# A change to a kernel

A Trainium2 kernel in raw Bass. Each change is traced through the code before it is run; then its result is given, and at the end why.

## The inputs

From the reference program:

~~~python
kernel_name = 'mk_gnn_ffn_d2_gnn_r32_d12b84'
~~~

The reference program's inputs, by name, type and shape:

~~~text
x: float32 [3125, 256]
src: int32 [50000]
dst: int32 [50000]
edge_type_8: int32 [50000]
L0_gnn_weight: float32 [8, 256, 256]
L0_gnn_gamma: float32 [256]
L0_gnn_beta: float32 [256]
L0_ffn_W_fx: float32 [256, 512]
L0_ffn_b_fx: float32 [512]
L0_ffn_W_x: float32 [256, 512]
L0_ffn_b_x: float32 [512]
L0_ffn_W_slice: float32 [64, 64]
L0_ffn_b_slice: float32 [64]
L0_ffn_W_q: float32 [64, 64]
L0_ffn_W_k: float32 [64, 64]
L0_ffn_W_v: float32 [64, 64]
L0_ffn_W_out: float32 [512, 256]
L0_ffn_b_out: float32 [256]
L0_ffn_temperature: float32 [1, 8, 1, 1]
L1_gnn_Wl1: float32 [256, 256]
L1_gnn_bl1: float32 [256]
L1_gnn_Wr1: float32 [256, 256]
L1_gnn_Wl2: float32 [256, 256]
L1_gnn_bl2: float32 [256]
L1_gnn_Wr2: float32 [256, 256]
L1_gnn_Wl3: float32 [256, 256]
L1_gnn_bl3: float32 [256]
L1_gnn_Wr3: float32 [256, 256]
L1_ffn_gate_w: float32 [256, 16]
L1_ffn_gate_b: float32 [16]
L1_ffn_w1: float32 [16, 256, 512]
L1_ffn_b1: float32 [16, 512]
L1_ffn_w2: float32 [16, 512, 256]
L1_ffn_b2: float32 [16, 256]
L1_ffn_gamma: float32 [256]
L1_ffn_beta: float32 [256]
~~~

## The kernel

This version passes the check below. Parts that the changes do not touch are left out, as marked.

~~~python
from contextlib import ExitStack, contextmanager
import concourse.bass as bass
from concourse import mybir
FP32 = mybir.dt.float32
I32 = mybir.dt.int32
U32 = mybir.dt.uint32
ALU = mybir.AluOpType
ACT = mybir.ActivationFunctionType
AX = mybir.AxisListType.X
P = 128
D = 256
KD = D // P
N = 3125
T = -(-N // P)
LAST = N - (T - 1) * P
NP = T * P
E = 50000
R = 8
EC = -(-E // P)
EK = -(-EC // P)
EP, EF = 125, 400
RING = 16
GROUP = RING // 2
PAIRS = -(-(EC + T - 1) // RING) * RING
ROUNDS = PAIRS // RING
HEADS, HD = 8, 64
INNER = HEADS * HD
HP = INNER // P
SCALE = HD ** -0.5
LAYERS = 3
# ... lines 31 to 33 left out
ETILES = (N * TOPK + X16 * (P - 1)) // P
EPS = 1e-5
NOWHERE = -1.0e6
class Chain:
    def __init__(self, eng, sem):
        self.eng, self.sem, self.n, self.shift = eng, sem, 0, 0
# ... lines 40 to 48 left out
    def loop(self, start, end, per):
        before, at = self.shift, self.n
        with self.eng.Fori(start, end) as i:
            self.shift = (i - start) * per + before
            yield i
            assert self.n - at == per, (self.n - at, per)
        self.shift, self.n = before, at + per * (end - start)
def node_tiles(eng, body, chain=None, per=0):
    body(0, 0, 0)
    body(1, 0, 1)
    loop = chain.loop(1, T // 2, 2 * per) if chain else eng.Fori(1, T // 2)
    with loop as i:
        body(2 * i, i, 0)
        body(2 * i + 1, i, 1)
    body(T - 1, T // 2, 0)
def first_use(t):
    return isinstance(t, int) and t < 2
def gnn_ffn_moe_program(nc, A, out):
    ctx = ExitStack()
    sems = {}
    def sem(name):
        if name not in sems:
            sems[name] = ctx.enter_context(nc.semaphore(name))
        return sems[name]
    def sb(name, shape, dt=FP32):
        return ctx.enter_context(nc.sbuf_tensor(name, shape, dt))
    with ctx:
        projected = nc.dram_tensor("projected", (NP * R, D), FP32)
        nodes = nc.dram_tensor("nodes", (NP, D), FP32)
# ... lines 78 to 82 left out
        acc = sb("acc", [P, (T + 1) * (D + 1)])
        accv = acc[:, :].rearrange("p (t d) -> p t d", d=D + 1)
        sw = sb("sw", [P, T * INNER])
        swv = sw[:, :].rearrange("p (t d) -> p t d", d=INNER)
        rows = sb("rows", [P, RING, D + 1])
        ident = sb("ident", [P, P])
        before = sb("before", [P, P])
        ones = sb("ones", [P, P])
        inv_n = sb("inv_n", [P, P])
        iota = sb("iota", [P, PAIRS + 2])
        pidx = sb("pidx", [P, EK])
        eps = sb("eps", [P, 1])
        onehot = sb("onehot", [P, 4, P])
        pair_dst = sb("pair_dst", [P, PAIRS + 2])
        pair_row0 = sb("pair_row0", [P, PAIRS], I32)
        pair_row = sb("pair_row", [P, PAIRS], I32)
# ... lines 99 to 104 stand in the diff
        hT = sb("hT", [P, 2, 4, P])
        wide = sb("wide", [P, 8, D])
        gamma_b, beta_b, bout_b, gf_b, bf_b = (wide[:, j, :] for j in range(5))
        bl_b = wide[:, 5:8, :]
        col = sb("col", [P, 4, D])
        w_fx = sb("w_fx", [P, KD, INNER])
        w_out = sb("w_out", [HD, HEADS, D])
        wc = sb("wc", [P, KD, INNER])
        bc = sb("bc", [P, INNER])
        sage_w = sb("sage_w", [P, LAYERS * 4, D])
        gate_w = sb("gate_w", [P, KD, X16])
        smalls = sb("smalls", [P, 640])
        small_i = sb("small_i", [P, 6, 32], I32)
        small_f = sb("small_f", [P, 10, 32])
        flag = sb("flag", [P, 1], I32)
# ... lines 120 to 135 left out
        def carve(tile, start, shape, dt=FP32):
            n = 1
            for s in shape[1:]:
                n *= s
            v = tile[0:shape[0], start:start + n]
            return (v.bitcast(dt) if dt != FP32 else v), start + n
# ... lines 142 to 186 left out
        tnT, a = carve(acc, a, [P, KD * INNER])
        tnT = tnT.rearrange("p (k n) -> p k n", k=KD)
        norm_row, a = carve(acc, a, [1, INNER])
        slice_t, a = carve(acc, a, [HD, INNER])
        q_t, a = carve(acc, a, [HD, INNER])
        k_t, a = carve(acc, a, [HD, INNER])
        v_s, a = carve(acc, a, [HD, INNER])
        attn, a = carve(acc, a, [HD, INNER])
        attn_t, o_t = q_t, k_t
        mid, a = carve(acc, a, [P, HP * D])
        mid = mid.rearrange("p (g d) -> p g d", g=HP)
        b_fx, a = carve(acc, a, [1, INNER])
        odd = wc[0:HD, :, :].rearrange("p k n -> p (k n)").rearrange("p (g d) -> p g d", g=HP)
        assert a <= (T + 1) * (D + 1), a
        sw_stage, a = carve(acc, 0, [P, 2 * INNER])
# ... lines 202 to 215 stand in the diff
        w2 = w2.rearrange("p (s k d) -> p s k d", s=2, k=KF)
        hidden, a = carve(sw, a, [P, 2 * KF * P])
# ... lines 218 to 235 left out
        ent_row, a = carve(sw, a, [P, ENTRIES], I32)
        ent_row2, a = carve(sw, a, [P, ENTRIES], I32)
        ent_tok, a = carve(sw, a, [P, ENTRIES], I32)
# ... lines 239 to 246 left out
        tile_xi, a = carve(sw, a, [P, ETILES], I32)
        slot_tok, a = carve(sw, a, [P, ETILES], I32)
        assert a <= T * INNER, a
        ps = [ctx.enter_context(nc.psum_tensor(f"bank{j}", [P, 512], FP32)) for j in range(8)]
# ... lines 251 to 257 stand in the diff
        @block.sync
        def _(sp):
# ... lines 260 to 308 left out
            table = projected.ap().rearrange("(t p r) d -> t p (r d)", p=P, r=R)
            def store_projected(t, use, slot):
                sp.wait_ge(sem("proj_copied"), t + 1)
                sp.dma_start(table[bass.ds(t, 1), :, :].rearrange("a p n -> p (a n)"), proj[:, slot, :])\
                    .then_inc(sem(f"proj_stored{slot}"), 16)
            node_tiles(sp, store_projected)
# ... lines 315 to 318 left out
            sp.wait_ge(sem("h_ready"), 2 * T)
            sp.dma_start(b_fx, A["L0_ffn_b_fx"].unsqueeze(0)).then_inc(sem("b_fx_in"), 16)
# ... lines 321 to 331 stand in the diff
            sp.dma_start(slots.ap().rearrange("(p c) a -> p (c a)", p=P), slot_tok)\
                .then_inc(sem("slots_cleared"), 16)
            for j in range(RING):
                sp.wait_ge(sem(f"rows_in{j}"), scattered(j))
# ... lines 336 to 338 left out
            def load_expert(c, use, slot):
                e = sp.value_load(tile_xi[0:1, bass.ds(c, 1)], min_val=0, max_val=X16 - 1)
                if not first_use(c):
# ... lines 342 to 372 left out
        def _(pool):
# ... lines 374 to 387 left out
            def stage(t, slot, out_, tile, ready, used):
                if ready:
                    pool.wait_ge(*ready)
                if not first_use(t):
                    pool.wait_ge(*used)
                pool.nop(nofuse=True)
                pool.tensor_copy(out_, tile[:, bass.ds(t, 1), 0:out_.shape[1]].rearrange("p a n -> p (a n)"))\
                    .then_inc(sem("tile_staged"), 1)
            node_tiles(pool, lambda t, use, slot: stage(
                t, slot, h_stage1[:, slot, :], h, (sem("h_ready"), t + 1), (sem("transposed"), t - 1)))
            pool.wait_ge(sem("flag_ready"), 1)
            late = pool.value_load(flag[0:1, 0:1], min_val=0, max_val=E)
            with pool.If(late > 0):
# ... lines 401 to 408 left out
                with pool.Fori(0, EF) as c:
# ... lines 410 to 414 left out
                    pool.indirect_dma_start(out=in_order.ap(), out_offset=bass.IndirectOffsetOnAxis(ap=fone_idx, axis=0),
                                            in_=fone_pay, in_offset=None).then_inc(sem("f_moved"), 16)
# ... lines 417 to 427 left out
            pool.memset(onehot[:, 0, 0:1], 0.0).then_inc(sem("edges_ready"), 1)
            pool.wait_ge(sem("edges_ready"), 1)
# ... lines 430 to 437 stand in the diff
                    pool.nop(nofuse=True)
                    pool.tensor_copy(staged[:, g, :], index[:, bass.ds(t, GROUP)]).then_inc(sem("staged"), 1)
# ... lines 440 to 459 stand in the diff
                pool.wait_ge(sem("sw_ready"), t + 1)
                pool.nop(nofuse=True)
# ... lines 462 to 467 left out
            with pool.Fori(1, T // 2) as i:
# ... lines 469 to 473 left out
            keep_weights(T - 1, 0)
            pool.wait_ge(sem("sw_kept"), T)
# ... lines 476 to 493 stand in the diff
            pool.memset(slot_tok, 0).then_inc(sem("slots_set"), 1)
            pool.wait_ge(sem("toks"), 1)
            pool.wait_ge(sem("places"), 1)
            pool.wait_ge(sem("slots_cleared"), 16)
            def scatter(j0, m, parts, g, before_):
                for k in before_:
                    pool.wait_ge(*k)
                pool.nop(nofuse=True)
                pool.tensor_copy(staged[0:parts, g, 0:m], ent_row[0:parts, bass.ds(j0, m)])\
                    .then_inc(sem("staged"), 1)
                pool.tensor_copy(staged_tok[0:parts, g, 0:m], ent_tok[0:parts, bass.ds(j0, m)])\
                    .then_inc(sem("staged"), 1)
            def send(g, m, parts):
                for k in range(m):
                    pool.indirect_dma_start(
                        out=slots.ap(), out_offset=bass.IndirectOffsetOnAxis(ap=staged[0:parts, g, k:k + 1], axis=0),
                        in_=staged_tok[0:parts, g, k:k + 1], in_offset=None,
                    ).then_inc(sem(f"rows_in{g * GROUP + k}"), 16)
            for g in range(2):
                scatter(g * GROUP, GROUP, P, g, ())
                n += 2
                pool.wait_ge(sem("staged"), n)
                send(g, GROUP, P)
            with pool.Fori(1, 3) as i:
                for g in range(2):
                    scatter(i * RING + g * GROUP, GROUP, P, g,
                            [(sem(f"rows_in{g * GROUP + k}"), 16 * i + edge_rows) for k in range(GROUP)])
                    pool.wait_ge(sem("staged"), (i - 1) * 4 + (n + 2 * g + 2))
                    pool.nop(nofuse=True)
                    send(g, GROUP, P)
            n += 8
            scatter(3 * RING, TOPK, LAST, 0, [(sem(f"rows_in{k}"), edge_rows + 48) for k in range(GROUP)])
            n += 2
# ... lines 527 to 533 stand in the diff
            n += 2 * (ETILES // RING)
            pool.wait_ge(sem("y_stored0"), 16 * (ETILES // 2))
            pool.wait_ge(sem("y_stored1"), 16 * (ETILES // 2))
            pool.wait_ge(sem("x_used"), ETILES)
            gathers(0, expert_rows.ap(), ent_posi, "combined", 0, [n])
            with pool.Fori(1, 3) as i:
                gathers(i, expert_rows.ap(), ent_posi, "combined", 0, [n + i * 2])
            n += 6
            pool.wait_ge(sem("combined"), 2 * RING + GROUP)
            pool.tensor_copy(staged[:, 0, 0:TOPK], ent_posi[:, 3 * RING:3 * RING + TOPK]).then_inc(sem("staged"), 1)
            pool.wait_ge(sem("staged"), n + 1)
            for k in range(TOPK):
                pool.indirect_dma_start(
                    out=rows[:, k, 0:D], out_offset=None, in_=expert_rows.ap(),
                    in_offset=bass.IndirectOffsetOnAxis(ap=staged[:, 0, k:k + 1], axis=0),
                ).then_inc(sem(f"rows_in{k}"), 16)
        @block.scalar
        def _(act):
# ... lines 552 to 556 left out
            def project(t, use, slot):
# ... lines 558 to 560 left out
                act.copy(hT[:, slot, 0:KD, :], ps[slot][:, 0:D].rearrange("p (k n) -> p k n", k=KD))\
                    .then_inc(sem("hT_ready"), 1)
                if not first_use(t):
                    act.wait_ge(sem(f"proj_stored{slot}"), 16 * use)
                for j in range(4):
                    act.wait_ge(sem("p_mm"), t * 4 + (j + 1))
                    ins = act.copy(proj[:, slot, j * 512:(j + 1) * 512], ps[2 + j][:, :])
# ... lines 568 to 571 left out
            node_tiles(act, project)
            for m in range(6):
                act.wait_ge(sem("sage_tp"), m + 1)
                act.copy(sage_w[:, 2 * m:2 * m + 2, :], ps[m % 2][:, :].rearrange("p (k n) -> p k n", k=KD))\
                    .then_inc(sem("sage_done"), 1)
            for k in range(KD):
# ... lines 578 to 583 stand in the diff
            act.activation(col[:, 0, :], ps[5][:, 0:D], ACT.Sqrt, bias=eps[:, 0:1]).then_inc(sem("bn_sd"), 1)
            root(1)
            def scores(t, use, slot):
                act.wait_ge(sem("transposed"), t + (SCORES + 1))
                act.copy(hT[:, slot, 0:KD, :], ps[slot][:, 0:D].rearrange("p (k n) -> p k n", k=KD))\
                    .then_inc(sem("hT_ready"), 1)
                act.wait_ge(sem("l_shifted"), t + 1)
                v = swv[:, bass.ds(t, 1), :].rearrange("p a n -> p (a n)")
                act.activation(v, v, ACT.Exp).then_inc(sem("l_exp"), 1)
            node_tiles(act, scores)
            for k in range(KD):
                act.wait_ge(sem("tn_tp"), k + 1)
                act.copy(tnT[:, k, :], ps[k][:, :]).then_inc(sem("s_evac"), 1)
            act.wait_ge(sem("tn_tp"), 3)
            act.copy(norm_row, ps[2][0:1, :]).then_inc(sem("s_evac"), 1)
            act.wait_ge(sem("st_mm"), 1)
            act.copy(slice_t, ps[3][0:HD, :]).then_inc(sem("s_evac"), 1)
            for j, tile in enumerate((q_t, k_t, v_s)):
                act.wait_ge(sem("qkv_mm"), j + 1)
                act.copy(tile, ps[j][0:HD, :]).then_inc(sem("s_evac"), 1)
            act.wait_ge(sem("attn_shifted"), 1)
            act.activation(attn, attn, ACT.Exp, scale=SCALE).then_inc(sem("attn_exp"), 1)
            act.wait_ge(sem("attn_tp"), 1)
            act.copy(attn_t, ps[4][0:HD, :]).then_inc(sem("s_evac"), 1)
            act.wait_ge(sem("o_mm"), 1)
            act.copy(o_t, ps[5][0:HD, :]).then_inc(sem("s_evac"), 1)
            for g in range(HP):
                act.wait_ge(sem("m_mm"), g + 1)
                act.copy(mid[0:HD, g, :], ps[g][0:HD, 0:D]).then_inc(sem("mid_even"), 1)
                ins = act.copy(odd[:, g, :], ps[g][0:HD, D:2 * D])
# ... lines 614 to 616 left out
            def spread(t, use, slot):
                act.wait_ge(sem("transposed"), t + (SPREAD + 1))
                act.copy(hT[:, slot, :, :], ps[slot][:, :].rearrange("p (k n) -> p k n", k=4))\
# ... lines 620 to 634 stand in the diff
                act.copy(hT[:, slot, 0:KD, :], ps[slot][:, 0:D].rearrange("p (k n) -> p k n", k=KD))\
                    .then_inc(sem("hT_ready"), 1)
            node_tiles(act, gate_tile)
            act.wait_ge(sem("gate_diff"), 1)
            act.activation(gate_t[:, 1, :], gate_t[:, 0, :], ACT.Exp).then_inc(sem("gate_exp"), 1)
            def x_copy(c, slot):
                act.wait_ge(sem("x_used"), c + 1)
                act.copy(hT[:, slot, 0:KD, :], ps[slot][:, 0:D].rearrange("p (k n) -> p k n", k=KD))\
                    .then_inc(sem("hT_ready"), 1)
            def expert_act(c, slot, last=False):
                if not last:
# ... lines 646 to 652 left out
            with act.Fori(0, ETILES // 2 - 1) as i:
# ... lines 654 to 656 left out
            expert_act(ETILES - 1, 1, last=True)
            root(4)
        @block.tensor
        def _(pe):
            pe.wait_ge(sem("ident_ready"), 1)
            pe.wait_ge(sem("const"), 6)
            pe.wait_ge(sem("cum_ready"), 1)
            pe.matmul(ps[6][:, 0:T + 2], ones[0:EP, :], cum, start=True, stop=True).then_inc(sem("tot_mm"), 1)
# ... lines 665 to 672 stand in the diff
            pe.wait_ge(sem("w_rel_in"), 32)
            def project(t, use, slot):
                if not (isinstance(t, int) and t == T - 1):
                    transpose_h(t + 1, 1 - slot, h_stage1, 0)
                pe.wait_ge(sem("hT_ready"), t + 1)
                for j in range(4):
                    if not (isinstance(t, int) and t == 0):
                        pe.wait_ge(sem("p_evac"), t * 4 + (j - 3))
                    for k in range(KD):
                        ins = pe.matmul(ps[2 + j][:, :], hT[:, slot, k, :], w_rel_mm[:, k, j * 512:(j + 1) * 512],
# ... lines 683 to 685 left out
            node_tiles(pe, project)
# ... lines 687 to 713 left out
            for w in range(2):
                for k in range(EK):
# ... lines 716 to 723 stand in the diff
                        pe.wait_ge(sem("pair_added"), t - 3)
                    pe.wait_ge(sem(f"rows_in{k}"), r * (16 * ROUNDS) + (i * 16 + 16))
                    pe.matmul(ps[4 + k % 4][:, 0:D + 1], onehot[:, k % 4, :], rows[:, k, :],
                              start=True, stop=True).then_inc(sem("pair_done"), 1)
            def gather_edges(r):
                pair_sums(0, r, isinstance(r, int))
                with pe.Fori(1, ROUNDS) as i:
                    pair_sums(i, r, False)
            pe.wait_ge(sem("pair_tables"), 1)
            gather_edges(0)
            pe.wait_ge(sem("pair_added"), PAIRS)
            def column_mean(bank, v, done, last):
                pe.matmul(bank, inv_n[:, :], v[:, 0, 0:D], start=True, stop=False)
                with pe.Fori(1, T - 1) as t:
                    pe.matmul(bank, inv_n[:, :], tile_of(v, t)[:, 0:D], start=False, stop=False)
                pe.matmul(bank, inv_n[0:last, :], v[0:last, T - 1, 0:D], start=False, stop=True)\
                    .then_inc(sem(done), 1)
# ... lines 741 to 752 left out
            def scores(t, use, slot):
                if not (isinstance(t, int) and t == T - 1):
                    transpose_h(t + 1, 1 - slot, h_stage2, SCORES)
                pe.wait_ge(sem("hT_ready"), t + (SCORES + 1))
# ... lines 757 to 823 left out
            def transpose_sw(t, slot):
                pe.wait_ge(sem("tile_staged"), t + (SPREAD + 1))
                for g in range(HP):
                    ins = pe.transpose(ps[slot][:, g * P:(g + 1) * P], sw_stage[:, slot, g * P:(g + 1) * P],
                                       ident[:, :])
                ins.then_inc(sem("transposed"), 1)
            def spread(t, use, slot):
                if not (isinstance(t, int) and t == T - 1):
                    transpose_sw(t + 1, 1 - slot)
                pe.wait_ge(sem("hT_ready"), t + (SPREAD + 1))
                if not first_use(t):
                    pe.wait_ge(sem("o_added"), t - 1)
                for g in range(HP):
                    ins = pe.matmul(ps[4 + slot][:, 0:D], hT[:, slot, g, :], mid[:, g, :],
                                    start=g == 0, stop=g == HP - 1)
# ... lines 839 to 875 stand in the diff
            pe.matmul(ps[6][:, 32:32 + X16], before[:, :], counts, start=True, stop=True)\
                .then_inc(sem("counts_mm"), 1)
            def transpose_tokens(c, use, k16, slot):
                pe.wait_ge(sem(f"rows_in{k16}"), scattered(k16) + 16 + use * 16)
                for k in range(KD):
                    ins = pe.transpose(ps[slot][:, k * P:(k + 1) * P], rows[:, k16, k * P:(k + 1) * P], ident[:, :])
                ins.then_inc(sem("x_used"), 1)
            def expert(c, use, j, last=False):
                slot = j % 2
                pe.wait_ge(sem(f"expert_in{slot}"), use * (64 * RING // 2) + 64 * (j // 2 + 1))
                pe.wait_ge(sem("hT_ready"), c + (EXPERTS + 1))
                for f in range(KF):
                    for k in range(KD):
                        ins = pe.matmul(hid_bank(slot, f), w1[:, slot, k, f * P:(f + 1) * P],
                                        hT[:, slot, k, :], start=k == 0, stop=k == KD - 1)
# ... lines 891 to 907 left out
            use = ETILES // RING - 1
# ... lines 909 to 911 left out
        def _(dve):
            link = Chain(dve, sem("link"))
            dve.wait_ge(sem("const"), 6)
            link(dve.tensor_scalar(before[:, :], iota[:, 0:P], pidx[:, 0:1], None, ALU.is_gt))
            dve.tensor_scalar(ident[:, :], iota[:, 0:P], pidx[:, 0:1], None, ALU.is_equal).then_inc(sem("ident_ready"), 1)
# ... lines 917 to 929 left out
            def normalise(src, dst, k):
# ... lines 931 to 946 left out
                with dve.Fori(0, T) as t:
                    dve.tensor_scalar(dst[:, bass.ds(t, 1), 0:D].rearrange("p a n -> p (a n)"),
                                      src[:, bass.ds(t, 1), 0:D].rearrange("p a n -> p (a n)"),
                                      mv[:, bass.ds(t, 1), 0:1].rearrange("p a n -> p (a n)"),
                                      nrm[:, 2, bass.ds(t, 1)], ALU.subtract, ALU.mult).then_inc(sem("h_ready"), 1)
                dve.wait_ge(sem("h_ready"), (k + 1) * T)
# ... lines 953 to 994 left out
            first, last_, seg = (small_i[:, j, 0:T + 1] for j in range(3))
# ... lines 996 to 1049 left out
            dve.sem_inc(sem("pair_tables"), 1)
            def build_onehot(t, base, k):
                dve.tensor_scalar(onehot[:, k % 4, :], iota[:, 0:P], pair_dst[:, bass.ds(t, 1)], None, ALU.is_equal)\
                    .then_inc(sem("onehot_ready"), 1)
            def add_pairs(i, r, first):
                for k in range(RING):
                    t = i * RING + k
                    g = r * PAIRS + t
                    build_onehot(t + 2, 0, k + 2)
                    b = dve.value_load(pair_tile[0:1, bass.ds(t, 1)], min_val=0, max_val=T)
                    if not (first and k == 0):
                        dve.wait_ge(sem("pair_added"), g)
                    dve.wait_ge(sem("pair_done"), g + 1)
                    v = accv[:, bass.ds(b, 1), :].rearrange("p a n -> p (a n)")
                    dve.tensor_tensor(v, v, ps[4 + k % 4][:, 0:D + 1], ALU.add).then_inc(sem("pair_added"), 1)
            def gather_edges(r):
                link(dve.memset(acc[:, :], 0.0))
                for k in range(2):
                    build_onehot(k, 0, k)
                add_pairs(0, r, isinstance(r, int))
                with dve.Fori(1, ROUNDS) as i:
                    add_pairs(i, r, False)
            gather_edges(0)
            dve.wait_ge(sem("pair_added"), PAIRS)
# ... lines 1074 to 1099 left out
            def weights_tile(t, use, slot):
# ... lines 1101 to 1110 left out
                dve.tensor_tensor(sw_stage[:, slot, :].rearrange("p (a n) -> p a n", a=HEADS), v3,
                                  rs.unsqueeze(2).to_broadcast([P, HEADS, HD]), ALU.mult).then_inc(sem("sw_ready"), 1)
# ... lines 1113 to 1144 left out
            link(dve.tensor_tensor(av, av, rs.unsqueeze(2).to_broadcast([HD, HEADS, HD]), ALU.mult))
            dve.sem_inc(sem("attn_ready"), 1)
            def add_spread(t, use, slot):
# ... lines 1148 to 1150 left out
            node_tiles(dve, add_spread)
            dve.wait_ge(sem("o_added"), T)
# ... lines 1153 to 1206 stand in the diff
                                   gb_b.unsqueeze(1).to_broadcast([P, T, X16]), ALU.add))
            for t in range(T):
# ... lines 1209 to 1216 left out
            link.mark(dve.tensor_scalar(hs[:, 8:9], pidx[:, 0:1], float(LAST), 99.0, ALU.is_ge, ALU.mult))
            link(dve.tensor_copy(ent3, at8[:, :, 0:TOPK]))
            link(dve.tensor_scalar(ent3[:, T - 1, :], ent3[:, T - 1, :], hs[:, 8:9], None, ALU.add))
            with link.loop(0, X16, 1) as e:
# ... lines 1221 to 1256 left out
            def copy_y(c, use, slot):
                dve.wait_ge(sem("y_done"), c + 1)
                if not first_use(c):
                    dve.wait_ge(sem(f"y_stored{slot}"), 16 * use)
# ... lines 1261 to 1266 left out
            def combine(i, n):
                for k in range(n):
# ... lines 1269 to 1272 left out
                    dve.wait_ge(sem(f"rows_in{k}"), scattered(k) + 16 * (ETILES // RING) + (i * 16 + 16))
# ... lines 1274 to 1309 left out
~~~

## The check

Each version is built for the chip and then run in the instruction-level simulator with its race detector on. The run must end, and the outputs must be finite and agree with the reference within bounds. A version can fail by a data race, a semaphore race, a deadlock, NaN or inf, wrong values, a read of memory that it has not written, or a refusal by the build. The simulator fills memory that was never written with NaN and refuses most reads of bytes that still belong to an earlier tile.

## Change 1, to the kernel above

~~~diff
--- before.py
+++ after.py
@@ -99,6 +99,7 @@
         pair_tile = sb("pair_tile", [P, PAIRS], I32)
         staged = sb("staged", [P, 2, GROUP], I32)
         staged_tok = sb("staged_tok", [P, 2, GROUP], I32)
+        pair_index = sb("pair_index", [P, 2, GROUP], I32)
         bst = sb("bst", [P, T, 6])
         mv = sb("mv", [P, T, 2])
         nrm = sb("nrm", [P, 4, T])
@@ -202,14 +203,23 @@
         sw_stage = sw_stage.rearrange("p (s n) -> p s n", s=2)
         h_stage2, a = carve(acc, a, [P, 2 * D])
         h_stage2 = h_stage2.rearrange("p (s d) -> p s d", s=2)
-        stage4, a = carve(sw, 0, [P, 2 * 4 * P])
-        stage4 = stage4.rearrange("p (s n) -> p s n", s=2)
+        h_stage3, a = carve(sw, 0, [P, 2 * D])
+        h_stage3 = h_stage3.rearrange("p (s d) -> p s d", s=2)
         elu_v, a = carve(sw, a, [P, 2 * D])
         elu_v = elu_v.rearrange("p (s d) -> p s d", s=2)
         elu_n, a = carve(sw, a, [P, 2 * D])
         elu_n = elu_n.rearrange("p (s d) -> p s d", s=2)
         elu_e, a = carve(sw, a, [P, 2 * D])
         elu_e = elu_e.rearrange("p (s d) -> p s d", s=2)
+        elu_p, a = carve(sw, a, [P, 2 * D])
+        elu_p = elu_p.rearrange("p (s d) -> p s d", s=2)
+        layers_end = a
+        z_out, a = carve(sw, a, [P, 2 * D])
+        z_out = z_out.rearrange("p (s d) -> p s d", s=2)
+        root_part, a = carve(sw, a, [P, T * D])
+        root_part = root_part.rearrange("p (t d) -> p t d", t=T)
+        assert a <= T * INNER, a
+        a = layers_end
         w1, a = carve(sw, a, [P, 2 * KD * FF])
         w1 = w1.rearrange("p (s k f) -> p s k f", s=2, k=KD)
         w2, a = carve(sw, a, [P, 2 * KF * D])
@@ -251,7 +261,7 @@
         edge_rows = 16 * ROUNDS * (LAYERS + 1)
         def scattered(k):
             return edge_rows + 16 * (ENTRIES // RING + (1 if k < ENTRIES % RING else 0))
-        SCORES, SPREAD, SAGE, GATE, EXPERTS = T, 2 * T, 3 * T, 6 * T, 7 * T
+        SCORES, SPREAD, TABLE, GATE, EXPERTS = T, 2 * T, 3 * T, 6 * T, 7 * T
         def hid_bank(slot, f):
             return ps[(2 if slot == 0 else 6) + f // 2][:, f % 2 * P:(f % 2 + 1) * P]
         block = ctx.enter_context(nc.Block())
@@ -321,11 +331,14 @@
             sp.wait_ge(sem("odd_heads"), 1)
             sp.dma_start(mid[HD:P, :, :], odd).then_inc(sem("mid_moved"), 16)
             nodes_v = nodes.ap().rearrange("(t p) d -> p t d", p=P)
-            sp.wait_ge(sem("h_ready"), 3 * T)
-            sp.dma_start(nodes_v, h[:, :, 0:D]).then_inc(sem("nodes_stored"), 16)
-            with sp.Fori(0, LAYERS - 1) as layer:
-                sp.wait_ge(sem("layer_out"), layer * T + T)
-                sp.dma_start(nodes_v, h[:, :, 0:D]).then_inc(sem("nodes_stored"), 16)
+            def store_tables(layer):
+                def store(t, use, slot):
+                    sp.wait_ge(sem("z_copied"), t + layer * T + 1)
+                    sp.dma_start(nodes.ap()[bass.ds(t * P, P), :], z_out[:, slot, :])\
+                        .then_inc(sem(f"z_stored{slot}"), 16)
+                node_tiles(sp, store)
+            with sp.Fori(0, LAYERS) as layer:
+                store_tables(layer)
             sp.wait_ge(sem("h_ready"), 4 * T)
             sp.dma_start(nodes_v, h[:, :, 0:D]).then_inc(sem("nodes_stored"), 16)
             sp.wait_ge(sem("slots_set"), 1)
@@ -430,8 +443,15 @@
             pool.wait_ge(sem("sage_done"), 6)
             pool.memset(rows[:, :, D:D + 1], 1.0).then_inc(sem("rows_ones"), 1)
             pool.wait_ge(sem("rows_ones"), 1)
-            def gathers(i, table, index, done, base, count, groups=(0, 1)):
-                for g in groups:
+            def gather_group(g, table, indices):
+                for k in range(GROUP):
+                    slot = g * GROUP + k
+                    pool.indirect_dma_start(
+                        out=rows[:, slot, 0:D], out_offset=None, in_=table,
+                        in_offset=bass.IndirectOffsetOnAxis(ap=indices[:, g, k:k + 1], axis=0),
+                    ).then_inc(sem(f"rows_in{slot}"), 16)
+            def gathers(i, table, index, done, base, count):
+                for g in range(2):
                     t = i * RING + g * GROUP
                     if not (isinstance(i, int) and i == 0):
                         pool.wait_ge(sem(done), base + t + (GROUP - RING))
@@ -440,20 +460,17 @@
                     count[0] = count[0] + 1
                     pool.wait_ge(sem("staged"), count[0])
                     pool.nop(nofuse=True)
-                    for k in range(GROUP):
-                        slot = g * GROUP + k
-                        pool.indirect_dma_start(
-                            out=rows[:, slot, 0:D], out_offset=None, in_=table,
-                            in_offset=bass.IndirectOffsetOnAxis(ap=staged[:, g, k:k + 1], axis=0),
-                        ).then_inc(sem(f"rows_in{slot}"), 16)
-            def gather_edges(r, table, index):
-                gathers(0, table, index, "pair_done", r * PAIRS, [r * 2 * ROUNDS])
-                with pool.Fori(1, ROUNDS) as i:
-                    gathers(i, table, index, "pair_done", r * PAIRS, [r * 2 * ROUNDS + i * 2])
+                    gather_group(g, table, staged)
+            def gather_edges(r, table):
+                with pool.Fori(0, ROUNDS) as i:
+                    for g in range(2):
+                        pool.wait_ge(sem("index_staged"), i * 2 + (r * 2 * ROUNDS + g + 1))
+                        pool.nop(nofuse=True)
+                        gather_group(g, table, pair_index)
             pool.wait_ge(sem("pair_tables"), 1)
             pool.wait_ge(sem("proj_stored0"), 16 * (T // 2 + 1))
             pool.wait_ge(sem("proj_stored1"), 16 * (T // 2))
-            gather_edges(0, projected.ap(), pair_row0)
+            gather_edges(0, projected.ap())
             def stage_scores(t, slot):
                 stage(t, slot, h_stage2[:, slot, :], h, (sem("h_ready"), t + (T + 1)), (sem("transposed"), t + (SCORES - 1)))
             def keep_weights(t, slot):
@@ -476,18 +493,31 @@
             pool.wait_ge(sem("m_mm"), HP)
             node_tiles(pool, lambda t, use, slot: stage(
                 t, slot, sw_stage[:, slot, :], swv, None, (sem("transposed"), t + (SPREAD - 1))))
-            with pool.Fori(1, LAYERS + 1) as r:
-                pool.wait_ge(sem("nodes_stored"), 16 * r)
+            node_tiles(pool, lambda t, use, slot: stage(
+                t, slot, h_stage3[:, slot, :], h, (sem("h_ready"), t + (2 * T + 1)), (sem("transposed"), t + (TABLE - 1))))
+            def layer_tiles(layer):
+                def layer_tile(t, use, slot):
+                    n = layer * T
+                    pool.wait_ge(sem("elu_in"), t + n + 1)
+                    if not first_use(t):
+                        pool.wait_ge(sem("h_staged"), t + n - 1)
+                    pool.nop(nofuse=True)
+                    pool.tensor_scalar(elu_p[:, slot], elu_v[:, slot], 0.0, None, ALU.max)\
+                        .then_inc(sem("elu_pos"), 1)
+                    pool.wait_ge(sem("h_staged"), t + n + 1)
+                    pool.nop(nofuse=True)
+                    pool.tensor_copy(h[:, bass.ds(t, 1), 0:D].rearrange("p a n -> p (a n)"), h_stage3[:, slot, :])\
+                        .then_inc(sem("layer_out"), 1)
+                node_tiles(pool, layer_tile)
+            with pool.Fori(0, LAYERS) as layer:
+                for slot in range(2):
+                    pool.wait_ge(sem(f"z_stored{slot}"), (layer + 1) * (16 * ((T + 1 - slot) // 2)))
                 pool.nop(nofuse=True)
-                gather_edges(r, nodes.ap(), pair_row)
-                b = (r - 1) * T
-                def stage_layer(t, use, slot):
-                    pool.wait_ge(sem("pair_added"), r * PAIRS + PAIRS)
-                    stage(t, slot, stage4[:, slot, D:2 * D], h, None, (sem("transposed"), b + (t + (SAGE - 1))))
-                node_tiles(pool, stage_layer)
-            n = 2 * ROUNDS * (LAYERS + 1)
+                gather_edges(layer + 1, nodes.ap())
+                layer_tiles(layer)
+            n = 0
             node_tiles(pool, lambda t, use, slot: stage(
-                t, slot, stage4[:, slot, 0:D], h, (sem("h_ready"), t + (3 * T + 1)), (sem("transposed"), t + (GATE - 1))))
+                t, slot, h_stage3[:, slot, :], h, (sem("h_ready"), t + (3 * T + 1)), (sem("transposed"), t + (GATE - 1))))
             pool.wait_ge(sem("layers_done"), 1)
             pool.iota(ent_tok.rearrange("p (t k) -> p t k", k=TOPK), [[P, T], [0, TOPK]], base=0,
                       channel_multiplier=1).then_inc(sem("toks"), 1)
@@ -527,7 +557,7 @@
             pool.wait_ge(sem("staged"), n)
             send(0, TOPK, LAST)
             pool.wait_ge(sem("slot_tok_in"), 16)
-            pool.wait_ge(sem("nodes_stored"), 16 * (LAYERS + 1))
+            pool.wait_ge(sem("nodes_stored"), 16)
             gathers(0, nodes.ap(), slot_tok, "x_used", 0, [n])
             with pool.Fori(1, ETILES // RING) as i:
                 gathers(i, nodes.ap(), slot_tok, "x_used", 0, [n + i * 2])
@@ -578,6 +608,17 @@
                 act.wait_ge(sem("wx_tp"), k + 1)
                 act.copy(w_xT[:, :, k * P:(k + 1) * P], ps[2 + k][:, :].rearrange("p (g n) -> p g n", g=HP))\
                     .then_inc(sem("wxT_ready"), 1)
+            def stage_indices(i, r, index):
+                for g in range(2):
+                    if not (isinstance(i, int) and i == 0 and r is None):
+                        act.wait_ge(sem("pair_done"), i * RING + ((0 if r is None else r * PAIRS) + g * GROUP + GROUP - RING))
+                    act.nop(nofuse=True)
+                    act.copy(pair_index[:, g, :], index[:, bass.ds(i * RING + g * GROUP, GROUP)])\
+                        .then_inc(sem("index_staged"), 1)
+            act.wait_ge(sem("pair_tables"), 1)
+            stage_indices(0, None, pair_row0)
+            with act.Fori(1, ROUNDS) as i:
+                stage_indices(i, None, pair_row0)
             act.wait_ge(sem("centred"), 1)
             act.activation(squares, accv[:, 0:T, 0:D], ACT.Square).then_inc(sem("squared"), 1)
             act.wait_ge(sem("bn_var"), 1)
@@ -620,15 +661,66 @@
                     .then_inc(sem("hT_ready"), 1)
             node_tiles(act, spread)
             root(2)
-            with act.Fori(0, LAYERS) as layer:
-                b = layer * T
-                def layer_tile(t, use, slot):
-                    act.wait_ge(sem("transposed"), b + (t + (SAGE + 1)))
-                    act.copy(hT[:, slot, :, :], ps[slot][:, :].rearrange("p (k n) -> p k n", k=4))\
-                        .then_inc(sem("hT_ready"), 1)
-                    act.wait_ge(sem("elu_neg"), b + (t + 1))
-                    act.activation(elu_e[:, slot], elu_n[:, slot], ACT.Exp).then_inc(sem("elu_exp"), 1)
-                node_tiles(act, layer_tile)
+            def table_tile(t, layer, slot):
+                act.wait_ge(sem("transposed"), t + layer * T + (TABLE + 1))
+                act.copy(hT[:, slot, 0:KD, :], ps[slot][:, 0:D].rearrange("p (k n) -> p k n", k=KD))\
+                    .then_inc(sem("hT_ready"), 1)
+            def table_out(t, layer, use, slot):
+                act.wait_ge(sem("z_mm"), t + layer * T + 1)
+                stores = (T + 1 - slot) // 2
+                if not (first_use(t) and isinstance(layer, int) and layer == 0):
+                    act.wait_ge(sem(f"z_stored{slot}"), (layer * stores + use) * 16)
+                act.nop(nofuse=True)
+                act.copy(z_out[:, slot, :], ps[6 + slot][:, 0:D]).then_inc(sem("z_copied"), 1)
+            def first_table(t, use, slot):
+                table_tile(t, 0, slot)
+                table_out(t, 0, use, slot)
+            node_tiles(act, first_table)
+            def root_copies(i, layer):
+                act.wait_ge(sem("root_tp"), layer * T + (i + 1))
+                act.copy(hT[:, 0, 0:KD, :], ps[0][:, 0:D].rearrange("p (k n) -> p k n", k=KD))\
+                    .then_inc(sem("root_hT"), 1)
+            def root_stage(i, layer):
+                act.nop(nofuse=True)
+                act.copy(h_stage3[:, 0, :], h[:, bass.ds(i, 1), 0:D].rearrange("p a n -> p (a n)"))\
+                    .then_inc(sem("root_staged"), 1)
+            def gather_layer(layer):
+                stage_indices(0, layer + 1, pair_row)
+                act.wait_ge(sem("layer_out"), layer * T)
+                root_stage(0, layer)
+                root_copies(0, layer)
+                root_stage(1, layer)
+                with act.Fori(1, T - 1) as i:
+                    stage_indices(i, layer + 1, pair_row)
+                    root_copies(i, layer)
+                    root_stage(i + 1, layer)
+                stage_indices(T - 1, layer + 1, pair_row)
+                root_copies(T - 1, layer)
+                for i in range(T, ROUNDS):
+                    stage_indices(i, layer + 1, pair_row)
+            def layer_exp(t, layer, slot):
+                act.wait_ge(sem("elu_neg"), t + layer * T + 1)
+                act.activation(elu_e[:, slot], elu_n[:, slot], ACT.Exp).then_inc(sem("elu_exp"), 1)
+            with act.Fori(0, LAYERS - 1) as layer:
+                gather_layer(layer)
+                layer_exp(0, layer, 0)
+                layer_exp(1, layer, 1)
+                table_tile(0, layer + 1, 0)
+                with act.Fori(0, T // 2 - 1) as i:
+                    layer_exp(2 * i + 2, layer, 0)
+                    table_tile(2 * i + 1, layer + 1, 1)
+                    table_out(2 * i, layer + 1, i, 0)
+                    layer_exp(2 * i + 3, layer, 1)
+                    table_tile(2 * i + 2, layer + 1, 0)
+                    table_out(2 * i + 1, layer + 1, i, 1)
+                layer_exp(T - 1, layer, 0)
+                table_tile(T - 2, layer + 1, 1)
+                table_out(T - 3, layer + 1, T // 2 - 1, 0)
+                table_tile(T - 1, layer + 1, 0)
+                table_out(T - 2, layer + 1, T // 2 - 1, 1)
+                table_out(T - 1, layer + 1, T // 2, 0)
+            gather_layer(LAYERS - 1)
+            node_tiles(act, lambda t, use, slot: layer_exp(t, LAYERS - 1, slot))
             root(3)
             def gate_tile(t, use, slot):
                 act.wait_ge(sem("transposed"), t + (GATE + 1))
@@ -665,8 +757,8 @@
             pe.matmul(ps[7][:, 0:T + 2], before[0:EP, :], cum, start=True, stop=True).then_inc(sem("tot_mm"), 1)
             def tile_of(v, t):
                 return v[:, bass.ds(t, 1), :].rearrange("p a n -> p (a n)")
-            def transpose_h(t, slot, stage, phase):
-                pe.wait_ge(sem("tile_staged"), t + (phase + 1))
+            def transpose_h(t, slot, stage, before_):
+                pe.wait_ge(sem("tile_staged"), t + (before_ + 1))
                 for k in range(KD):
                     ins = pe.transpose(ps[slot][:, k * P:(k + 1) * P], stage[:, slot, k * P:(k + 1) * P], ident[:, :])
                 ins.then_inc(sem("transposed"), 1)
@@ -716,8 +808,8 @@
                     ins = pe.matmul(ps[6 + w][:, 0:PAIRS], edges_v[:, k, :, w], chosen_v[:, k, :],
                                     start=k == 0, stop=k == EK - 1)
                 ins.then_inc(sem("pairs_mm"), 1)
-            def pair_sums(i, r, first):
-                for k in range(RING):
+            def pair_sums(i, r, first, ks=range(RING)):
+                for k in ks:
                     t = r * PAIRS + (i * RING + k)
                     pe.wait_ge(sem("onehot_ready"), r * (PAIRS + 2) + (i * RING + k + 1))
                     if not (first and k < 4):
@@ -839,37 +931,65 @@
                 ins.then_inc(sem("spread_mm"), 1)
             transpose_sw(0, 0)
             node_tiles(pe, spread)
-            with pe.Fori(1, LAYERS + 1) as r:
-                gather_edges(r)
-                b = (r - 1) * T
-                def transposes(t, slot):
-                    pe.wait_ge(sem("agg_ready"), b + (t + 1))
-                    pe.wait_ge(sem("tile_staged"), b + (t + (SAGE + 1)))
-                    for q in range(4):
-                        ins = pe.transpose(ps[slot][:, q * P:(q + 1) * P], stage4[:, slot, q * P:(q + 1) * P],
-                                           ident[:, :])
-                    ins.then_inc(sem("transposed"), 1)
-                def layer_tile(t, use, slot):
+            def w_sage(layer, q):
+                return sage_w[:, bass.ds(layer * 4 + q, 1), :].rearrange("p a d -> p (a d)")
+            def table_tile(t, layer, slot):
+                pe.wait_ge(sem("hT_ready"), t + layer * T + (TABLE + 1))
+                if not (first_use(t) and isinstance(layer, int) and layer == 0):
+                    pe.wait_ge(sem("z_copied"), t + layer * T - 1)
+                for k in range(KD):
+                    ins = pe.matmul(ps[6 + slot][:, 0:D], hT[:, slot, k, :], w_sage(layer, k),
+                                    start=k == 0, stop=k == KD - 1)
+                ins.then_inc(sem("z_mm"), 1)
+            transpose_h(0, 0, h_stage3, TABLE)
+            def first_table(t, use, slot):
+                if not (isinstance(t, int) and t == T - 1):
+                    transpose_h(t + 1, 1 - slot, h_stage3, TABLE)
+                table_tile(t, 0, slot)
+            node_tiles(pe, first_table)
+            def root_tile(i, layer, first):
+                pe.wait_ge(sem("root_staged"), layer * T + (i + 1))
+                for k in range(KD):
+                    ins = pe.transpose(ps[0][:, k * P:(k + 1) * P], h_stage3[:, 0, k * P:(k + 1) * P], ident[:, :])
+                ins.then_inc(sem("root_tp"), 1)
+                pair_sums(i, layer + 1, first, range(0, GROUP))
+                pe.wait_ge(sem("root_hT"), layer * T + (i + 1))
+                if not (isinstance(i, int) and i == 0 and first):
+                    pe.wait_ge(sem("root_kept"), layer * T + i)
+                for k in range(KD):
+                    ins = pe.matmul(ps[2][:, 0:D], hT[:, 0, k, :], w_sage(layer, KD + k),
+                                    start=k == 0, stop=k == KD - 1)
+                ins.then_inc(sem("root_mm"), 1)
+                pair_sums(i, layer + 1, first, range(GROUP, RING))
+            def gather_layer(layer):
+                root_tile(0, layer, False)
+                with pe.Fori(1, T) as i:
+                    root_tile(i, layer, False)
+                for i in range(T, ROUNDS):
+                    pair_sums(i, layer + 1, False)
+            def transpose_out(t, layer, slot):
+                pe.wait_ge(sem("h_staged"), t + layer * T + 1)
+                for k in range(KD):
+                    ins = pe.transpose(ps[slot][:, k * P:(k + 1) * P], h_stage3[:, slot, k * P:(k + 1) * P], ident[:, :])
+                ins.then_inc(sem("transposed"), 1)
+            with pe.Fori(0, LAYERS - 1) as layer:
+                gather_layer(layer)
+                transpose_out(0, layer, 0)
+                def next_table(t, use, slot):
                     if not (isinstance(t, int) and t == T - 1):
-                        transposes(t + 1, 1 - slot)
-                    pe.wait_ge(sem("hT_ready"), b + (t + (SAGE + 1)))
-                    if not first_use(t):
-                        pe.wait_ge(sem("elu_read"), b + (t - 1))
-                    for q in range(4):
-                        w = sage_w[:, bass.ds((r - 1) * 4 + q, 1), :].rearrange("p a d -> p (a d)")
-                        ins = pe.matmul(ps[2 + slot][:, 0:D], hT[:, slot, q, :], w, start=q == 0, stop=q == 3)
-                    ins.then_inc(sem("g_mm"), 1)
-                transposes(0, 0)
-                node_tiles(pe, layer_tile)
+                        transpose_out(t + 1, layer, 1 - slot)
+                    table_tile(t, layer + 1, slot)
+                node_tiles(pe, next_table)
+            gather_layer(LAYERS - 1)
             def gate_tile(t, use, slot):
                 if not (isinstance(t, int) and t == T - 1):
-                    transpose_h(t + 1, 1 - slot, stage4, GATE)
+                    transpose_h(t + 1, 1 - slot, h_stage3, TABLE + T)
                 pe.wait_ge(sem("hT_ready"), t + (GATE + 1))
                 for k in range(KD):
                     ins = pe.matmul(ps[7][:, bass.ds(t * X16, X16)], hT[:, slot, k, :], gate_w[:, k, :],
                                     start=k == 0, stop=k == KD - 1)
                 ins.then_inc(sem("gate_mm"), 1)
-            transpose_h(0, 0, stage4, GATE)
+            transpose_h(0, 0, h_stage3, TABLE + T)
             node_tiles(pe, gate_tile)
             pe.wait_ge(sem("counts_ready"), 1)
             pe.matmul(ps[6][:, 0:X16], ones[:, :], counts, start=True, stop=True).then_inc(sem("counts_mm"), 1)
@@ -1153,54 +1273,69 @@
             link(dve.tensor_tensor(x[:, :, :], x[:, :, :], bout_b.unsqueeze(1).to_broadcast([P, T, D]), ALU.add))
             normalise(x, h, 2)
             rdeg = nrm[:, 2, :]
-            with link.loop(1, LAYERS + 1, 3) as r:
-                gather_edges(r)
-                dve.wait_ge(sem("pair_added"), r * PAIRS + PAIRS)
-                b = (r - 1) * T
+            def gather_layer(layer, bl):
+                def keep_root(i):
+                    dve.wait_ge(sem("root_mm"), layer * T + (i + 1))
+                    dve.tensor_tensor(root_part[:, bass.ds(i, 1), :].rearrange("p a n -> p (a n)"), ps[2][:, 0:D],
+                                      bl, ALU.add).then_inc(sem("root_kept"), 1)
+                link(dve.memset(acc[:, :], 0.0))
+                for k in range(2):
+                    build_onehot(k, 0, k)
+                add_pairs(0, layer + 1, False)
+                keep_root(0)
+                with dve.Fori(1, T) as i:
+                    add_pairs(i, layer + 1, False)
+                    keep_root(i)
+                for i in range(T, ROUNDS):
+                    add_pairs(i, layer + 1, False)
+            def elu_in(t, layer, slot):
+                n = layer * T
+                if not first_use(t):
+                    dve.wait_ge(sem("elu_pos"), t + n - 1)
+                dve.scalar_tensor_tensor(elu_v[:, slot], accv[:, bass.ds(t, 1), 0:D].rearrange("p a n -> p (a n)"),
+                                         rdeg[:, bass.ds(t, 1)],
+                                         root_part[:, bass.ds(t, 1), :].rearrange("p a n -> p (a n)"),
+                                         ALU.mult, ALU.add).then_inc(sem("elu_in"), 1)
+                dve.wait_ge(sem("elu_in"), t + n + 1)
+                if not first_use(t):
+                    dve.wait_ge(sem("elu_exp"), t + n - 1)
+                dve.nop(nofuse=True)
+                dve.tensor_scalar(elu_n[:, slot], elu_v[:, slot], 0.0, None, ALU.min).then_inc(sem("elu_neg"), 1)
+            def elu_out(t, layer, slot, last):
+                n = layer * T
+                dve.wait_ge(sem("elu_exp"), t + n + 1)
+                dve.wait_ge(sem("elu_pos"), t + n + 1)
+                if not first_use(t):
+                    dve.wait_ge(sem("layer_out"), t + n - 1)
+                    if not last:
+                        dve.wait_ge(sem("transposed"), t + (layer + 1) * T + (TABLE - 1))
+                dve.nop(nofuse=True)
+                dve.scalar_tensor_tensor(h_stage3[:, slot], elu_e[:, slot], -1.0, elu_p[:, slot], ALU.add, ALU.add)\
+                    .then_inc(sem("h_staged"), 1)
+            def layer_tiles(layer, last):
+                dve.wait_ge(sem("pair_added"), layer * PAIRS + 2 * PAIRS)
+                dve.wait_ge(sem("root_kept"), layer * T + T)
                 link(dve.tensor_scalar(rdeg, accv[:, 0:T, D], 1.0, None, ALU.max))
                 link(dve.reciprocal(rdeg, rdeg))
-                def aggregate(t, slot):
-                    if not first_use(t):
-                        dve.wait_ge(sem("transposed"), b + (t + (SAGE - 1)))
-                    dve.tensor_scalar(stage4[:, slot, 0:D], accv[:, bass.ds(t, 1), 0:D].rearrange("p a n -> p (a n)"),
-                                      rdeg[:, bass.ds(t, 1)], None, ALU.mult).then_inc(sem("agg_ready"), 1)
-                def elu_in(t, use, slot):
-                    dve.wait_ge(sem("g_mm"), b + (t + 1))
-                    if not first_use(t):
-                        dve.wait_ge(sem("layer_out"), b + (t - 1))
-                    dve.tensor_tensor(elu_v[:, slot], ps[2 + slot][:, 0:D],
-                                      bl_b[:, bass.ds(r - 1, 1), :].rearrange("p a n -> p (a n)"), ALU.add)\
-                        .then_inc(sem("elu_read"), 1)
-                    dve.wait_ge(sem("elu_read"), b + (t + 1))
-                    dve.tensor_scalar(elu_n[:, slot], elu_v[:, slot], 0.0, None, ALU.min)\
-                        .then_inc(sem("elu_neg"), 1)
-                def elu_out(t, use, slot):
-                    dve.wait_ge(sem("elu_exp"), b + (t + 1))
-                    dve.scalar_tensor_tensor(elu_v[:, slot], elu_v[:, slot], 0.0, elu_e[:, slot], ALU.max, ALU.add)\
-                        .then_inc(sem("elu_sum"), 1)
-                    dve.wait_ge(sem("elu_sum"), b + (t + 1))
-                    dve.tensor_scalar(h[:, bass.ds(t, 1), 0:D].rearrange("p a n -> p (a n)"), elu_v[:, slot],
-                                      -1.0, None, ALU.add).then_inc(sem("layer_out"), 1)
-                aggregate(0, 0)
-                aggregate(1, 1)
-                elu_in(0, 0, 0)
-                with dve.Fori(0, T // 2 - 1) as i:
-                    aggregate(2 * i + 2, 0)
-                    elu_in(2 * i + 1, i, 1)
-                    elu_out(2 * i, i, 0)
-                    aggregate(2 * i + 3, 1)
-                    elu_in(2 * i + 2, i, 0)
-                    elu_out(2 * i + 1, i, 1)
-                aggregate(T - 1, 0)
-                elu_in(T - 2, 0, 1)
-                elu_out(T - 3, 0, 0)
-                elu_in(T - 1, 0, 0)
-                elu_out(T - 2, 0, 1)
-                elu_out(T - 1, 0, 0)
+                elu_in(0, layer, 0)
+                elu_in(1, layer, 1)
+                elu_out(0, layer, 0, last)
+                elu_in(2, layer, 0)
+                elu_out(1, layer, 1, last)
+                with dve.Fori(1, T // 2) as i:
+                    elu_in(2 * i + 1, layer, 1)
+                    elu_out(2 * i, layer, 0, last)
+                    elu_in(2 * i + 2, layer, 0)
+                    elu_out(2 * i + 1, layer, 1, last)
+                elu_out(T - 1, layer, 0, last)
+            with link.loop(0, LAYERS - 1, 3) as layer:
+                gather_layer(layer, bl_b[:, bass.ds(layer, 1), :].rearrange("p a n -> p (a n)"))
+                layer_tiles(layer, False)
+            gather_layer(LAYERS - 1, bl_b[:, LAYERS - 1, :])
+            layer_tiles(LAYERS - 1, True)
             dve.wait_ge(sem("layer_out"), LAYERS * T)
             link(dve.tensor_tensor(x[:, :, :], x[:, :, :], h[:, :, 0:D], ALU.add))
             dve.sem_inc(sem("layers_done"), 1)
-            dve.wait_ge(sem("nodes_stored"), 16 * LAYERS)
             normalise(x, h, 3)
             dve.wait_ge(sem("gate_mm"), T)
             link(dve.tensor_tensor(logits, ps[7][:, 0:T * X16].rearrange("p (t e) -> p t e", t=T),
~~~

### Trace

1. Hunks in order.
- `pair_index` is added to SBUF (64 B per partition).
- The `sw` carve swaps `stage4` for `h_stage3`, adds `elu_p`, and overlays `z_out` and `root_part` on the later expert region.
- `SAGE` becomes `TABLE`.
- SP stores 25 table tiles per layer from `z_out` instead of whole `h`.
- Pool's edge gathers read `pair_index` on `index_staged`; pool also gets `layer_tiles`, and `n` restarts at 0.
- The `nodes_stored` wait becomes 16.
- ACT gains `stage_indices`, table copies, root staging and exps.
- PE gains tables (ps[6], ps[7]) and root tiles (ps[0], ps[2]) interleaved with `pair_sums`.
- DVE gets `keep_root`, a new ELU order, and loses a `nodes_stored` wait.

2. Constants: T=25, EC=391, PAIRS=416, ROUNDS=26, LAYERS=3. `range(T, ROUNDS)` is the single round 25, so ACT, PE and DVE all cover 26 rounds.

3. Carve. `h_stage3` 512 plus four ELU buffers of 512 gives 2560; the old sum was 1024+1536=2560, so `w1` starts where it did. `z_out` ends at 3072 and `root_part` at 3072+6400=9472, under 12800. Does a later carve get written while `root_part` lives? Pool's `ent_tok` iota and `slot_tok` memset follow `layers_done`, and SP's expert loads follow `h_ready` 4T. Some carve names are left out; nothing printed collides.

4. First write over old `swv`. Pool stages all 25 `sw_stage` tiles before `h_stage3`. ACT's first `z_out` write needs `z_mm`, behind `tile_staged` 3T+1, so pool's `swv` reads are over.

5. Phase counts. `transposed` and `hT_ready`: 3T before, T for the first table, 2T in the loop, giving 6T = GATE. Root work uses `root_tp` and `root_hT` and does not disturb them. `tile_staged`: three phases, the first table (to 4T), then gate, matching PE's `TABLE + T`. `staged` has no earlier increments now, so `n = 0` makes the scatter waits 2, 4, then `(i - 1) * 4 + (n + 2 * g + 2)`=6, 8, consistent.

6. Indices. ACT overwrites `pair_index[:, g]` for round i after `pair_done` reaches r·416+16i+8g-8. At i=1, g=0 that is 8: pairs 0 to 7 are done, each after its `rows_in`, so both the indirect reads and the row slots are free. At r=1, i=0, g=1 it is 416. Pool waits 2i+52r+g+1, matching two increments per round. Do int32 values survive ScalarE's FP32 path? Largest row is below 25600, exact.

7. Table stores. Slot 0 has 13 stores a layer, slot 1 has 12; ACT waits `(layer * stores + use) * 16`. Tile 24 of layer 1 waits (13+12)·16=400, exactly the prior slot-0 stores. Pool waits 208 and 192 times layer+1. One store per slot is in flight, avoiding the shared-semaphore hazard the Trainium skill describes in its DMA page. Could a new table overwrite `nodes` while old gathers read? The new `z_copied` follows `h_staged`, which follows all `pair_added`. Closed.

8. ps[6]/ps[7] are shared by tables and pair sums. The first pair matmul into ps[6] waits `rows_in2`, which follows pool's `z_stored` wait, SP's `z_copied` and ACT's read. Back the other way, `table_tile(0, layer+1)` waits `hT_ready`, behind DVE's wait on every `pair_added`. The PSUM page's bank collision is therefore excluded both ways.

9. Root path, ps[0]/ps[2], `h_stage3` slot 0. ACT stages 0, copies 0, stages 1; loop i=1..23 copies i and stages i+1; then copies 24. Each `root_stage(i+1)` follows the `root_tp` wait of i. PE's next transpose into ps[0] follows its `root_hT` wait, and the ps[2] overwrite waits `root_kept` at layer·25+i. `hT[:, 0]` is overwritten only after a later `root_tp`, while PE matmuls complete in order.

10. Does the gather interleave lock? At round i ACT needs `pair_done` 16i (previous round complete), then `root_tp` i+1; PE transposes before this round's sums. Pairs 0-7 need indices already staged, and from DVE their `onehot_ready` and the `pair_added` of earlier pairs. `root_kept` i comes after DVE's adds of round i-1. DVE's `keep_root(i)` needs `root_mm`, issued after pair 7 and not needing later DVE work beyond `pair_added` of earlier pairs. No cycle.

11. ELU phase. DVE order is in0, in1, out0, in2, out1, then in3, out2, in4, out3, to in24, out23, out24. Pool does pos(t), then copy(t) after `h_staged`. ACT runs exp0, exp1, T0, then exp2, T1, out0, exp3, T2, out1. exp3 needs z_mm 0, which needs transpose 1, which needs DVE out1 and exp1: earlier. out2 needs `transposed` of tile 0 and `layer_out` 1: both reached. At the end i=10 gives exp22, T21, out20, exp23, T22, out21; the tail is exp24, T23, out22, T24, out23, out24. Every tile appears once.

12. Reuse in ELU. `elu_v` waits `elu_pos` of t-2, `elu_n` waits `elu_exp` of t-2, and `elu_p` waits `h_staged` of t-2. Is `elu_e` overwritten early? exp(t) waits `elu_neg` of t, a DVE instruction after out(t-2) on a strict FIFO. `h_stage3` waits pool's `layer_out` and PE's `transposed`; the last layer has no transposes and skips that wait. For t=0, 1 the `root_kept` total orders earlier readers.

13. Arithmetic and operands. Weights 0-1 multiplied the aggregate and 2-3 `h`; tables use k and root uses KD+k. Mean of h·W equals mean(h)·W, with column D still counting degree. (e-1)+max(v,0) is the ELU. `keep_root` has one PSUM input; pool touches SBUF only. `link.loop` per=3 matches memset, max and reciprocal.

14. Removed DVE wait on `nodes_stored`: `h` is no longer a DMA source until after `h_ready` 4T, and ACT's root reads precede `root_kept`. Final nodes store is the only `nodes_stored` increment, so 16 fits. Nothing remains open there.

15. Forecast: no fault emerged. The riskiest new access is the ps[6]/ps[7] sharing between table copies and pair sums, closed by `rows_in` behind pool's `z_stored` wait. Residual doubt rests on omitted `sw` carves and ACT's int32 copy.

Verdict before the run: it passes the check (chance of passing: 80 in 100).

### Result

The version passed the check.

## Why change 1 passed

A near version failed with a data race:

~~~text
RaceCondition: Single-core race (core 0)
WRITE(sw) without proper synchronization with prior op READ(sw) which is Pool instruction #1027, but this WRITE is only synchronized with Pool instructions through #1026.
Prior Instruction I-897 :  PL TensorCopy out=[dt.float32@h_now_set+6168:[[6425, 128], [1, 256]]] in=[dt.float32@sw_set:[[12800, 128], [1, 256]]]  update:S[layer_out]++1
Current Instruction I-1783 : ACT TensorCopy out=[dt.float32@sw_set:[[12800, 128], [1, 256]]] in=[dt.float32@h_now_set:[[6425, 128], [1, 256]]]  update:S[root_staged]++1
~~~

From that version to this one:

~~~diff
--- before.py
+++ after.py
@@ -687,4 +687,5 @@
             def gather_layer(layer):
                 stage_indices(0, layer + 1, pair_row)
+                act.wait_ge(sem("layer_out"), layer * T)
                 root_stage(0, layer)
                 root_copies(0, layer)
@@ -757,6 +758,6 @@
             def tile_of(v, t):
                 return v[:, bass.ds(t, 1), :].rearrange("p a n -> p (a n)")
-            def transpose_h(t, slot, stage, phase):
-                pe.wait_ge(sem("tile_staged"), t + (phase + 1))
+            def transpose_h(t, slot, stage, before_):
+                pe.wait_ge(sem("tile_staged"), t + (before_ + 1))
                 for k in range(KD):
                     ins = pe.transpose(ps[slot][:, k * P:(k + 1) * P], stage[:, slot, k * P:(k + 1) * P], ident[:, :])
@@ -983,5 +984,5 @@
             def gate_tile(t, use, slot):
                 if not (isinstance(t, int) and t == T - 1):
-                    transpose_h(t + 1, 1 - slot, h_stage3, GATE)
+                    transpose_h(t + 1, 1 - slot, h_stage3, TABLE + T)
                 pe.wait_ge(sem("hT_ready"), t + (GATE + 1))
                 for k in range(KD):
@@ -989,5 +990,5 @@
                                     start=k == 0, stop=k == KD - 1)
                 ins.then_inc(sem("gate_mm"), 1)
-            transpose_h(0, 0, h_stage3, GATE)
+            transpose_h(0, 0, h_stage3, TABLE + T)
             node_tiles(pe, gate_tile)
             pe.wait_ge(sem("counts_ready"), 1)
~~~

The place where the near version broke is slot 0 of `h_stage3`, which does two jobs. Pool's last `layer_tile` copy of a layer (t=24, slot 0) reads it into `h`, and ACT's `root_stage(0, layer)` of the next layer writes it. ACT's other waits do not cover that reader. `table_out(T - 1, ...)` follows `h_staged` and PE's transpose, and `stage_indices` waits only on `pair_done` counts reached earlier. Pool's copy increments only `layer_out`.

The line that closes it is `act.wait_ge(sem("layer_out"), layer * T)`, placed before `root_stage(0, layer)`. It asks 25 at layer 1 and 50 at layer 2. At layer 0 it asks 0, and the earlier `transposed` waits order the first table's readers.

The near version lacks that line. It also passes `GATE` instead of `TABLE + T` to `transpose_h` for the gate: by the code that waits for `tile_staged` to reach 6·25+1=151, while the five staging phases give 125. That is a separate fault, a wait that is never met; the message does not report it, and it plays no part in this race. Its message names the pair: the Pool TensorCopy reads `sw_set` at offset 0 and writes `h_now_set+6168`, which is 24·257, tile 24. The ACT TensorCopy that updates `root_staged` writes the same bytes. ACT was synchronized only through Pool #1026, and the read is #1027. The rule comes from the message and the code: a writer on another engine must be ordered after the reader's completion, by a direct wait or through a chain of waits. That near version on a chip: not run.

The trace in hindsight. The pass was forecast without the deciding line: step 9 checks `root_stage(i+1)` against `root_tp` but never asks who last read slot 0 before `root_stage(0, layer)`. Step 12 says "the `root_kept` total orders earlier readers". That holds for Pool's last copy of a layer through ACT's `layer_out` wait, which the trace does not quote. Step 15 picks ps[6]/ps[7] as the riskiest access; that sharing is closed, but the near version failed elsewhere. Step 3 rested partly on left-out carves. The pass settles those carves and the int32 copy on ACT, in the simulator only.

To carry over. When a staging slot gains a second writer on another engine, as `h_stage3` does here, list every reader from the previous loop trip, and check that the new writer's first write waits, directly or through a chain of waits, for each of them to complete.
